# A change to a kernel

A Trainium2 kernel in raw Bass. Each change is traced through the code before it is run; then its result is given, and at the end why.

## The inputs

From the reference program:

~~~python
kernel_name = 'mk_xattn_ffn_d1_seqx_r2_95a615'
~~~

The reference program's inputs, by name, type and shape:

~~~text
x: float32 [1, 4096, 512]
ctx_1024: float32 [1, 3202, 512]
L0_xattn_Wq: float32 [512, 512]
L0_xattn_bq: float32 [512]
L0_xattn_Wk: float32 [512, 512]
L0_xattn_bk: float32 [512]
L0_xattn_Wv: float32 [512, 512]
L0_xattn_bv: float32 [512]
L0_xattn_Wo: float32 [512, 512]
L0_xattn_bo: float32 [512]
L0_ffn_W_enc: float32 [512, 1024]
L0_ffn_b_enc: float32 [1024]
L0_ffn_W_s2c: float32 [1024, 64]
L0_ffn_b_s2c: float32 [64]
L0_ffn_Wr: float32 [64, 8]
L0_ffn_br: float32 [8]
L0_ffn_W1: float32 [8, 64, 512]
L0_ffn_b1: float32 [8, 512]
L0_ffn_W2: float32 [8, 512, 64]
L0_ffn_b2: float32 [8, 64]
L0_ffn_W_c2s: float32 [64, 1024]
L0_ffn_b_c2s: float32 [1024]
L0_ffn_W_dec: float32 [1024, 512]
L0_ffn_b_dec: float32 [512]
L0_ffn_ln_g: float32 [512]
L0_ffn_ln_b: float32 [512]
~~~

## The kernel

This version passes the check below. Parts that the changes do not touch are left out, as marked.

~~~python
from contextlib import ExitStack
import concourse.bass as bass
from concourse import mybir
F32 = mybir.dt.float32
F32R = mybir.dt.float32r
BF16 = mybir.dt.bfloat16
ALU = mybir.AluOpType
ACT = mybir.ActivationFunctionType
AX_X = mybir.AxisListType.X
P = 128
BLK = 512
NQ = 4096
NK = 3202
NK_PAD = 3584
D = 512
DC = D // P
H = 16
HD = 32
HG = P // HD
NG = H // HG
SCALE = HD ** -0.5
EPS = 1e-5
QB = NQ // BLK
KB = NK_PAD // BLK
KT = -(-NK // P)
# ... lines 26 to 28 left out
FC = FH // P
M = 64
E = 8
EH = 512
EC = EH // P
def as_f32(ap):
    return ap.bitcast(F32)
def hold(eng, sem, value, passed):
    eng.wait_ge(sem, value)
    eng.sem_inc(passed, 1)
class Tools:
    def __init__(self, nc, ctx):
        self.nc, self.ctx = nc, ctx
    def sb(self, name, shape, dt=F32):
        return self.ctx.enter_context(self.nc.sbuf_tensor(name, shape, dt))
    def banks(self, n, name):
        return [self.ctx.enter_context(self.nc.psum_tensor(f"{name}{i}", [P, BLK], F32)) for i in range(n)]
    def sem(self, name):
        return self.ctx.enter_context(self.nc.semaphore(name))
def project_keys_values(nc, ctxT, wkT, wvT, bk, bv, kT_hi, kT_lo, v_dram):
    ctx = ExitStack()
    with ctx:
# ... lines 51 to 60 left out
        bank = t.banks(4, "kv_bank")
        passed = t.sem("kv_bias_loaded_sp_passed")
# ... lines 63 to 69 left out
        bank_free = t.sem("kv_bank_free")
# ... lines 71 to 80 left out
        with nc.Block() as block:
# ... lines 82 to 116 left out
                def body(b, u, before, more):
                    for n in range(DC):
                        act.wait_ge(job_done, JOBS * b + n + 1)
                        if n == 0:
                            act.wait_ge(bias_loaded, 32)
                            act.wait_ge(k_stored[u], 32 * before)
                        act.activation(k_hi[:, u, n], bank[n][:, :], ACT.Identity, bias=bk_col[:, n:n + 1]).then_inc(k_hi_ready, 1)
                    if more:
                        act.wait_ge(c_loaded[1 - u], 16 * (before + 1 + u))
                        for c in range(DC):
                            act.activation(c_hi[:, 1 - u, c], c_in[:, 1 - u, c], ACT.Copy).then_inc(c_hi_ready, 1)
                blocks(act, body)
            @block.vector
            def _(dve):
                dve.sem_inc(bank_free, 4)
                for w, (hi, lo) in enumerate(((wk_hi, wk_lo), (wv_hi, wv_lo))):
                    dve.wait_ge(w_hi_ready, w + 1)
                    dve.tensor_tensor(lo[:, :, :], w_in[:, w], as_f32(hi[:, :, :]), ALU.subtract).then_inc(w_lo_ready, 1)
                    if w == 0:
                        for c in range(DC):
                            dve.wait_ge(c_hi_ready, c + 1)
                            dve.tensor_tensor(c_lo[:, 0, c], c_in[:, 0, c], as_f32(c_hi[:, 0, c]), ALU.subtract).then_inc(c_lo_ready, 1)
                def body(b, u, before, more):
                    dve.wait_ge(bias_loaded, 32)
                    for n in range(DC):
                        dve.wait_ge(k_hi_ready, DC * b + n + 1)
                        dve.scalar_tensor_tensor(k_lo[:, u, n], bank[n][:, :], bk_col[:, n:n + 1], as_f32(k_hi[:, u, n]),
                                                 ALU.add, ALU.subtract).then_inc(bank_free, 1)
                    for n in range(DC):
                        dve.wait_ge(job_done, JOBS * b + DC + n + 1)
                        if n == 0:
                            dve.wait_ge(v_stored[u], 16 * before)
                        dve.tensor_tensor(v_out[:, u, n], bank[n][:, :], bv_all[:, :], ALU.add).then_inc(bank_free, 1)
                        if more:
                            dve.wait_ge(c_hi_ready, DC * (b + 1) + n + 1)
                            dve.tensor_tensor(c_lo[:, 1 - u, n], c_in[:, 1 - u, n], as_f32(c_hi[:, 1 - u, n]),
                                              ALU.subtract).then_inc(c_lo_ready, 1)
                blocks(dve, body)
            @block.tensor
            def _(pe):
                pe.wait_ge(w_lo_ready, 1)
                def body(b, u, before, more):
                    pe.wait_ge(c_lo_ready, DC * (b + 1))
                    for n in range(JOBS):
                        pe.wait_ge(bank_free, JOBS * b + n + 1)
                        if n == DC:
                            pe.wait_ge(w_lo_ready, 2)
                        first = True
                        for c in range(DC):
                            if n < DC:
                                cols = slice(n * P, (n + 1) * P)
                                terms = [(wk_hi[:, c, cols], c_hi[:, u, c]), (wk_hi[:, c, cols], c_lo[:, u, c]),
                                         (wk_lo[:, c, cols], c_hi[:, u, c])]
                            else:
                                cols = slice((n - DC) * P, (n - DC + 1) * P)
                                terms = [(c_hi[:, u, c, cols], wv_hi[:, c]), (c_hi[:, u, c, cols], wv_lo[:, c]),
                                         (c_lo[:, u, c, cols], wv_hi[:, c])]
                            for k, (lhsT, rhs) in enumerate(terms):
                                mm = pe.matmul(bank[n % DC][:, :], lhsT, rhs, start=first, stop=(c == DC - 1 and k == 2))
                                first = False
                        mm.then_inc(job_done, 1)
                blocks(pe, body)
def project_queries(nc, x, wqT, bq, ident, neg_half, eps, qT_hi, qT_lo):
    ctx = ExitStack()
    with ctx:
# ... lines 182 to 193 left out
        bank = t.banks(4, "q_bank")
        tbank = t.banks(4, "q_tbank")
        passed = t.sem("q_bias_loaded_sp_passed")
# ... lines 197 to 214 left out
        with nc.Block() as block:
            @block.sync
            def _(sp):
# ... lines 218 to 223 left out
                def first(b, u, before):
# ... lines 225 to 227 left out
            def _(pool):
# ... lines 229 to 234 left out
                def process(b, u, before, prepare_next):
                    if prepare_next:
                        prepare_next()
                    cols = bass.ds(b * BLK, BLK)
                    pool.wait_ge(q_lo_ready, 4 + DC * (b + 1))
                    pool.dma_start(qT_hi[:, cols].rearrange("(c p) n -> p c n", p=P), as_f32(q_hi[:, u])).then_inc(q_stored[u], 16)
                    pool.dma_start(qT_lo[:, cols].rearrange("(c p) n -> p c n", p=P), as_f32(q_lo[:, u])).then_inc(q_stored[u], 16)
# ... lines 242 to 245 left out
            def _(act):
# ... lines 247 to 252 left out
                def process(b, u, before, prepare_next):
                    for n in range(DC):
# ... lines 255 to 260 left out
                        act.activation(q_hi[:, u, n], bank[n][:, :], ACT.Identity, bias=bq_col[:, n:n + 1]).then_inc(q_hi_ready, 1)
                blocks(act, prepare, process)
            @block.vector
            def _(dve):
                def normalise_stats(b, u):
                    for k in range(4):
                        dve.bn_stats(stats[:, u, k], x_in[:, u, k]).then_inc(stats_ready, 1)
                    hold(dve, stats_ready, 4 * (b + 1), passed_dve)
                    for k in range(4):
                        dve.bn_aggr(mean_var[:, u, k], stats[:, u, k]).then_inc(mv_ready, 1)
                def normalise(b, u):
                    dve.wait_ge(rstd_ready, b + 1)
                    for k in range(4):
                        dve.tensor_scalar(xn[:, u, k], x_in[:, u, k], mean_var[:, u, k, 0:1], rstd[:, u, k:k + 1],
                                          ALU.subtract, ALU.mult).then_inc(xn_ready, 1)
                def low_parts(b, u):
                    for c in range(DC):
                        dve.wait_ge(xT_hi_ready, DC * b + c + 1)
                        dve.tensor_tensor(xT_lo[:, u, c], tbank[c][:, :], as_f32(xT_hi[:, u, c]), ALU.subtract).then_inc(xT_lo_ready, 1)
                def q_low(b, u, n):
                    dve.wait_ge(q_hi_ready, DC * b + n + 1)
                    dve.scalar_tensor_tensor(q_lo[:, u, n], bank[n][:, :], bq_col[:, n:n + 1], as_f32(q_hi[:, u, n]),
                                             ALU.add, ALU.subtract).then_inc(q_lo_ready, 1)
                def first(b, u, before):
                    dve.sem_inc(q_lo_ready, 4)
                    dve.wait_ge(x_loaded[0], 16)
                    normalise_stats(0, 0)
                    normalise(0, 0)
                    low_parts(0, 0)
                    dve.wait_ge(w_hi_ready, 1)
                    dve.tensor_tensor(wq_lo[:, :, :], w_in[:, :, :], as_f32(wq_hi[:, :, :]), ALU.subtract).then_inc(w_lo_ready, 1)
                    dve.wait_ge(bias_loaded, 16)
                def process(b, u, before, prepare_next):
# ... lines 294 to 297 left out
                    if prepare_next:
                        normalise(b + 1, 1 - u)
# ... lines 300 to 304 left out
                blocks(dve, first, process)
            @block.tensor
            def _(pe):
                def prepare(b, u, before):
                    pe.wait_ge(xn_ready, 4 * (b + 1))
                    pe.wait_ge(xT_lo_ready, DC * b)
                    for c in range(DC):
                        for k in range(4):
                            mm = pe.transpose(tbank[c][:, k * P:(k + 1) * P], xn[:, u, k, c * P:(c + 1) * P], ident[:, :])
                        mm.then_inc(xT_done, 1)
                def process(b, u, before, prepare_next):
                    for n in range(DC):
                        if n == 2 and prepare_next:
                            prepare_next()
                        if n == 0:
                            pe.wait_ge(xT_lo_ready, DC * (b + 1))
                            pe.wait_ge(w_lo_ready, 1)
                        pe.wait_ge(q_lo_ready, DC * b + n + 1)
                        for c in range(DC):
                            cols = slice(n * P, (n + 1) * P)
                            for k, (w, xx) in enumerate(((wq_hi, xT_hi), (wq_hi, xT_lo), (wq_lo, xT_hi))):
                                mm = pe.matmul(bank[n][:, :], w[:, c, cols], xx[:, u, c],
                                               start=(c == 0 and k == 0), stop=(c == DC - 1 and k == 2))
                        mm.then_inc(job_done, 1)
                blocks(pe, prepare, process)
# ... lines 330 to 336 stand in the diff
    return min(j + 1, KB)
STEPS = [(j, kt) for j in range(QB) for kt in range(key_tiles(j))]
# ... lines 339 to 345 stand in the diff
PO_BEFORE = [sum(pool_adds(j, kt) for j, kt in STEPS[:s]) for s in range(ST + 1)]
def max_units(j):
    units = []
    for r in range(4):
        seen = min((4 * j + r + 1) * P, NK)
        for h in range(HG):
            for c in range(key_chunks(j)):
                n = min(BLK, seen - c * BLK)
                first_masked = (4 * j + r) * P - c * BLK
                masked = min(P, n - first_masked) if first_masked < n else 0
                units.append((r, h, c, n, first_masked, masked))
    return units
# ... lines 358 to 368 stand in the diff
        t = Tools(nc, ctx)
        k_sb = t.sb("k_sb", [P, HG, KT * P], F32R)
        v_sb = t.sb("v_sb", [P, KT, P])
        q_sb = [t.sb(f"q_sb{i}", [P, HG, BLK], F32R) for i in range(QBUFS)]
        pT = t.sb("pT", [P, SLOTS, HG, BLK])
        ones = t.sb("ones", [P, HD])
        part_sum = t.sb("part_sum", [P, 2, HG, BLK])
        row_max = t.sb("row_max", [P, 2, 4, HG, KB])
        neg_max = t.sb("neg_max", [P, 4, HG])
# ... lines 378 to 389 stand in the diff
        v_loaded = [t.sem(f"v_loaded{c}") for c in range(KB)]
        unit_done, unit_max = t.sem("unit_done"), t.sem("unit_max")
        neg_ready = t.sem("neg_ready")
        maxT_done, max_rows = t.sem("maxT_done"), t.sem("max_rows")
        s_done = t.sem("s_done")
        exp_done = t.sem("exp_done")
        p_used = t.sem("p_used")
        pool_added = t.sem("pool_added")
# ... lines 398 to 488 stand in the diff
            def _(dve):
# ... lines 490 to 602 stand in the diff
                        if pool_sums(j, kt):
# ... lines 604 to 641 stand in the diff
        t = Tools(nc, ctx)
        w_in = t.sb("o_w_in", [P, DC, D])
        wo_hi, wo_lo = t.sb("wo_hi", [P, DC, D], F32R), t.sb("wo_lo", [P, DC, D], F32R)
        bo_all = t.sb("bo_all", [P, D])
        a_in = t.sb("a_in", [P, 2, DC, BLK])
        a_hi, a_lo = t.sb("a_hi", [P, 2, DC, BLK], F32R), t.sb("a_lo", [P, 2, DC, BLK], F32R)
        x_in = t.sb("o_x_in", [P, 2, 4, D])
        x1 = t.sb("x1", [P, 2, 4, D])
        xn = t.sb("o_xn", [P, 2, 4, D])
        stats = t.sb("o_stats", [P, 2, 4, 6])
        mean_var = t.sb("o_mean_var", [P, 2, 4, 2])
# ... lines 653 to 655 left out
        bank, tbank = t.banks(4, "o_job_bank"), t.banks(4, "o_tbank")
        passed = t.sem("wo_loaded_sp_passed")
# ... lines 658 to 670 left out
        def blocks(eng, ahead, process, behind):
            ahead(0, 0, 0)
            ahead(1, 1, 0)
            process(0, 0, 0)
            with eng.Fori(0, PAIRS) as i:
                for k in (1, 2):
                    u = k % 2
                    ahead(2 * i + k + 1, 1 - u, i + 1)
# ... lines 679 to 685 left out
        with nc.Block() as block:
            @block.sync
            def _(sp):
                sp.dma_start(w_in[:, :, :], woT.rearrange("(c p) n -> p c n", p=P)).then_inc(w_loaded, 16)
                sp.dma_start(bo_all[:, :], bo.partition_broadcast(P)).then_inc(bias_loaded, 16)
                def store(b, u, before):
                    rows = bass.ds(b * BLK, BLK)
                    hold(sp, x1_ready, 4 * (b + 1), passed)
                    sp.dma_start(x1_dram[rows, :].rearrange("(t p) n -> p t n", p=P), x1[:, u]).then_inc(x1_stored[u], 16)
                def store_t(b, u, before):
                    cols = bass.ds(b * BLK, BLK)
                    hold(sp, t_lo_ready, DC * (b + 1), passed)
                    sp.dma_start(xT_hi[:, cols].rearrange("(c p) n -> p c n", p=P), as_f32(t_hi[:, :, :])).then_inc(t_stored, 16)
                    sp.dma_start(xT_lo[:, cols].rearrange("(c p) n -> p c n", p=P), as_f32(t_lo[:, :, :])).then_inc(t_stored, 16)
                def load(b, u, before):
                    hold(sp, a_lo_ready, DC * (b - 1) if not isinstance(b, int) else DC * max(0, b - 1), passed)
                    hold(sp, x1_ready, 4 * (b - 1) if not isinstance(b, int) else 4 * max(0, b - 1), passed)
                    cols = bass.ds(b * BLK, BLK)
# ... lines 704 to 706 left out
                for u in range(2):
                    hold(sp, x1_stored[u], 16 * (QB // 2), passed)
                hold(sp, t_stored, 32 * QB, passed)
            @block.scalar
            def _(act):
                act.wait_ge(w_loaded, 16)
                act.activation(wo_hi[:, :, :], w_in[:, :, :], ACT.Copy).then_inc(w_hi_ready, 1)
                def split(b, u, before):
                    act.wait_ge(a_loaded[u], 16 * (before + 1))
                    act.wait_ge(job_done, 4 * (b - 1) if not isinstance(b, int) else 0)
# ... lines 717 to 725 left out
            def _(pool):
                pool.wait_ge(bias_loaded, 16)
                def split(b, u, before):
                    for c in range(DC):
                        pool.wait_ge(a_hi_ready, DC * b + c + 1)
                        pool.tensor_tensor(a_lo[:, u, c], a_in[:, u, c], as_f32(a_hi[:, u, c]), ALU.subtract).then_inc(a_lo_ready, 1)
# ... lines 732 to 734 left out
                def invert(b, u, before):
                    pool.wait_ge(mv_ready, 4 * (b + 1))
                    pool.tensor_tensor(var_eps[:, u], mean_var[:, u, :, 1], eps[:, :], ALU.add).then_inc(eps_ready, 1)
                    pool.wait_ge(eps_ready, b + 1)
                    pool.tensor_tensor(rstd[:, u], var_eps[:, u], neg_half[:, 0:4], ALU.pow).then_inc(rstd_ready, 1)
                blocks(pool, split, invert, nothing)
            @block.vector
            def _(dve):
                dve.wait_ge(w_hi_ready, 1)
                dve.tensor_tensor(wo_lo[:, :, :], w_in[:, :, :], as_f32(wo_hi[:, :, :]), ALU.subtract).then_inc(w_lo_ready, 1)
                def residual(b, u, before):
                    dve.wait_ge(x1_stored[u], 16 * before)
                    for k in range(4):
                        dve.wait_ge(job_done, 4 * b + k + 1)
                        dve.wait_ge(xb_ready, 4 * b + k + 1)
                        dve.tensor_tensor(x1[:, u, k], bank[k][:, :], x_in[:, u, k], ALU.add).then_inc(x1_ready, 1)
# ... lines 751 to 760 left out
                def normalise(b, u):
                    dve.wait_ge(rstd_ready, b + 1)
                    for k in range(4):
                        dve.tensor_scalar(xn[:, u, k], x1[:, u, k], mean_var[:, u, k, 0:1], rstd[:, u, k:k + 1],
                                          ALU.subtract, ALU.mult).then_inc(xn_ready, 1)
                def behind(b, u, before):
                    for c in range(DC):
                        dve.wait_ge(t_hi_ready, DC * b + c + 1)
                        dve.tensor_tensor(t_lo[:, c], tbank[c][:, :], as_f32(t_hi[:, c]), ALU.subtract).then_inc(t_lo_ready, 1)
# ... lines 770 to 773 left out
            def _(pe):
                pe.wait_ge(w_lo_ready, 1)
                def project(b, u, before):
                    for n in range(4):
# ... lines 778 to 780 left out
                        rows = slice(n * P, (n + 1) * P)
                        for c in range(DC):
                            for k, (a, w) in enumerate(((a_hi, wo_hi), (a_hi, wo_lo), (a_lo, wo_hi))):
                                mm = pe.matmul(bank[n][:, :], a[:, u, c, rows], w[:, c], start=(c == 0 and k == 0),
                                               stop=(c == DC - 1 and k == 2))
                        mm.then_inc(job_done, 1)
                def transpose(b, u, before):
                    pe.wait_ge(xn_ready, 4 * (b + 1))
                    pe.wait_ge(t_lo_ready, DC * b)
                    for c in range(DC):
                        for k in range(4):
                            mm = pe.transpose(tbank[c][:, k * P:(k + 1) * P], xn[:, u, k, c * P:(c + 1) * P], ident[:, :])
                        mm.then_inc(t_done, 1)
# ... lines 794 to 799 left out
JOB_GATE = [FC + GATE_AT + p for p in range(PAIR)]
JOB_C2S = [FC + E * EC + PAIR + m for m in range(FC)]
assert JOBS % RING == 0
def feed_forward(nc, xT_hi, xT_lo, x1_dram, w, ident, neg_half, eps, out):
    ctx = ExitStack()
# ... lines 805 to 900 left out
        passed = t.sem("f_x1_loaded_sp_passed")
# ... lines 902 to 933 left out
                def body(b, u, before):
                    pool.wait_ge(x1_loaded, 16 * (b + 1))
                    for k in range(4):
                        pool.tensor_tensor(xb[:, k], xb[:, k], lnb_all[:, :], ALU.add).then_inc(xb_ready, 1)
                    pool.wait_ge(dist_ready, b + 1)
                    pool.tensor_tensor(expd[:, :, :], base_e[:, :, :], logits[:, :, :], ALU.pow).then_inc(expd_ready, 1)
                    pool.wait_ge(mv_ready, 4 * (b + 1))
                    pool.tensor_tensor(var_eps[:, :], mean_var[:, :, 1], eps[:, :], ALU.add).then_inc(eps_ready, 1)
                    pool.wait_ge(eps_ready, b + 1)
                    pool.tensor_tensor(rstd[:, :], var_eps[:, :], neg_half[:, 0:4], ALU.pow).then_inc(rstd_ready, 1)
                    pool.wait_ge(out_ready, 4 * (b + 1))
                    pool.dma_start(out[bass.ds(b * BLK, BLK), :].rearrange("(t p) n -> p t n", p=P), y[:, :, :]).then_inc(out_stored, 16)
# ... lines 946 to 1158 left out
    ctx = ExitStack()
# ... lines 1160 to 1163 left out
        kT_hi, kT_lo = scratch("kT_hi", (D, NK_PAD), F32), scratch("kT_lo", (D, NK_PAD), F32)
        v_dram = scratch("v_dram", (NK_PAD, D), F32)
        qT_hi, qT_lo = scratch("qT_hi", (D, NQ), F32), scratch("qT_lo", (D, NQ), F32)
# ... lines 1167 to 1169 left out
        ident, ident_b = t.sb("ident", [P, P]), t.sb("ident_b", [P, P], BF16)
        mask, maskT = t.sb("mask", [P, P], BF16), t.sb("maskT", [P, P], BF16)
# ... lines 1172 to 1223 left out
~~~

## The check

Each version is built for the chip and then run in the instruction-level simulator with its race detector on. The run must end, and the outputs must be finite and agree with the reference within bounds. A version can fail by a data race, a semaphore race, a deadlock, NaN or inf, wrong values, a read of memory that it has not written, or a refusal by the build. The simulator fills memory that was never written with NaN and refuses most reads of bytes that still belong to an earlier tile.

## Change 1, to the kernel above

~~~diff
--- before.py
+++ after.py
@@ -330,7 +330,8 @@
 R_HI, R_MID, R_LO, R_MAX = 0, HD, 2 * HD, 3 * HD
 R_END = R_MAX + 2 * HG
 SLOTS = 4
-QBUFS = 3
+QBUFS = 4
+S_RING, M_RING = 3, 3
 def key_tiles(j):
     return min(4 * j + 4, KT)
 def key_chunks(j):
@@ -339,7 +340,9 @@
 ST = len(STEPS)
 FIRST_STEP = [STEPS.index((j, 0)) for j in range(QB)] + [ST]
 def pool_sums(j, kt):
-    return j > 0 and kt % 3 != 2 and kt < key_tiles(j) - 2
+    if j == 0 or kt >= key_tiles(j) - 2:
+        return False
+    return kt % 3 != 2 if j < QB - 1 else kt % 2 == 1 or kt == 0
 def pool_adds(j, kt):
     return pool_sums(j, kt) and kt != 0
 PO = sum(pool_adds(j, kt) for j, kt in STEPS)
@@ -358,11 +361,62 @@
 UNITS = [max_units(j) for j in range(QB)]
 NU = sum(map(len, UNITS))
 UNITS_BEFORE = [sum(map(len, UNITS[:j])) for j in range(QB + 1)]
-def spread(j):
-    n = len(UNITS[j + 1]) if j + 1 < QB else 0
-    quarters = 4 * (key_tiles(j) - 2)
-    return [[n * (4 * s + k + 1) // quarters - n * (4 * s + k) // quarters if s < key_tiles(j) - 2 else 0
-             for k in range(4)] for s in range(key_tiles(j))]
+def max_jobs():
+    jobs, late = [], []
+    for j in range(QB):
+        for i in range(len(UNITS[j])):
+            jobs.append((j, i))
+            if i == 2 and late:
+                jobs.append((late.pop(), None))
+        late.append(j)
+    return jobs + [(late.pop(), None)]
+MAX_JOBS = max_jobs()
+LEAD_BLOCKS = 3
+FIRST_LEAD = MAX_JOBS.index((0, None)) + 1
+LEAD = MAX_JOBS.index((LEAD_BLOCKS - 1, None)) + 1
+T_SCORES, T_VALUES, T_UNIT_APART = 217, 1040, 400
+def plan(first, last):
+    t, at = 0, []
+    for j, kt in STEPS:
+        width = BLK - max(0, kt - 4 * j) * P
+        at.append([])
+        for piece in range(6):
+            at[-1].append(t)
+            if piece < 4:
+                t += T_SCORES * width // BLK
+            elif piece == 4 or not pool_sums(j, kt):
+                t += T_VALUES
+    jobs = []
+    for q in range(FIRST_LEAD if first else LEAD, len(MAX_JOBS)):
+        j = MAX_JOBS[q][0]
+        release = at[min(FIRST_STEP[j - QBUFS + 1] + 3, ST - 1)][0] if j >= QBUFS else 0
+        if j == QBUFS - 1:
+            release = at[3][0]
+        jobs.append((0, q, release, at[max(0, FIRST_STEP[j] - 2)][0]))
+    if not last:
+        for q in range(LEAD):
+            j = MAX_JOBS[q][0]
+            jobs.append((1, q, at[FIRST_STEP[QB - 1] + min(4 * j + 8, key_tiles(QB - 1) - 1)][0], t))
+    begin = 0
+    when = [begin + (t - begin) * n / len(jobs) for n in range(len(jobs))]
+    nxt = t + T_UNIT_APART
+    for n in reversed(range(len(jobs))):
+        when[n] = nxt = min(when[n], jobs[n][3], nxt - T_UNIT_APART)
+    for n in range(len(jobs)):
+        when[n] = max(when[n], jobs[n][2], when[n - 1] if n else 0)
+    n, steps = 0, []
+    for s in range(ST):
+        steps.append([])
+        for piece in range(6):
+            steps[-1].append([])
+            while n < len(jobs) and (when[n] <= at[s][piece] or (s == ST - 1 and piece == 5)):
+                steps[-1][-1].append(jobs[n][:2])
+                n += 1
+    return steps
+PLANS = {(first, last): plan(first, last) for first, last in ((True, False), (False, False), (False, True))}
+def reach(eng, sem, n):
+    if not isinstance(n, int) or n > 0:
+        eng.wait_ge(sem, n)
 def attend(nc, qT_hi, qT_lo, kT_hi, kT_lo, v_dram, aT, ident_b, mask, maskT, head_rows):
     ctx = ExitStack()
     with ctx:
@@ -378,12 +432,10 @@
         neg_parts = t.sb("neg_parts", [P, 4, HG, 2], BF16)
         o_sb, den_sb = t.sb("o_sb", [P, 2, BLK]), t.sb("den_sb", [P, 2, BLK])
         rden, a_out = t.sb("rden", [P, BLK]), t.sb("a_out", [P, 2, BLK])
-        s_bank = ctx.enter_context(nc.psum_tensor("s_bank", [P, HG, BLK], F32))
-        m_bank = t.banks(2, "m_bank")
+        s_bank, m_bank = t.banks(S_RING, "s_bank"), t.banks(M_RING, "m_bank")
         [o_bank] = t.banks(1, "o_bank")
         [den_bank] = t.banks(1, "den_bank")
-        passed = t.sem("att_const_ready_sp_passed")
-        passed_pe = t.sem("att_pe_passed")
+        passed, passed_pe = t.sem("att_sp_passed"), t.sem("att_pe_passed")
         const_ready = t.sem("att_const_ready")
         q_loaded = [t.sem(f"q_loaded{i}") for i in range(QBUFS)]
         k_loaded = [t.sem(f"k_loaded{c}") for c in range(KB)]
@@ -398,91 +450,116 @@
         block_done, block_copied = t.sem("block_done"), t.sem("block_copied")
         rden_ready, a_ready = t.sem("rden_ready"), t.sem("a_ready")
         a_stored = [t.sem("a_stored0"), t.sem("a_stored1")]
-        q_uses = [len([j for j in range(QB) if j % QBUFS == i]) for i in range(QBUFS)]
+        TILES = HG * ST
+        def groups(eng, body):
+            body(0, True, False)
+            with eng.Fori(1, NG - 1) as g:
+                body(g, False, False)
+            body(NG - 1, False, True)
         with nc.Block() as block:
             @block.sync
             def _(sp):
-                with sp.Fori(0, NG) as g:
-                    def load_q(j):
-                        buf = j % QBUFS
-                        prev = j - QBUFS if j >= QBUFS else max(i for i in range(QB) if i % QBUFS == buf)
-                        last = FIRST_STEP[prev + 1] + (ST if j >= QBUFS else 0)
-                        hold(sp, s_done, 2 * ST * g + 2 * last, passed)
-                        for row, src in ((R_HI, qT_hi), (R_MID, qT_lo), (R_LO, qT_hi)):
-                            sp.dma_start(as_f32(q_sb[buf][row:row + HD, :, :]),
-                                         src[bass.ds(g * P, P), j * BLK:(j + 1) * BLK].rearrange("(h d) n -> d h n", d=HD)
-                                         ).then_inc(q_loaded[buf], 16)
-                    load_q(0)
-                    for c in range(KB):
-                        n = min(BLK, KT * P - c * BLK)
-                        last = FIRST_STEP[QB - 1] + min(4 * c + 4, KT)
-                        hold(sp, s_done, 2 * ST * g + 2 * last, passed)
-                        for row, src in ((R_HI, kT_hi), (R_MID, kT_hi), (R_LO, kT_lo)):
-                            sp.dma_start(as_f32(k_sb[row:row + HD, :, c * BLK:c * BLK + n]),
-                                         src[bass.ds(g * P, P), c * BLK:c * BLK + n].rearrange("(h d) n -> d h n", d=HD)
-                                         ).then_inc(k_loaded[c], 16)
-                        hold(sp, p_used, ST * g + last, passed)
-                        sp.dma_start(v_sb[:, 4 * c:4 * c + n // P, :],
-                                     v_dram[c * BLK:c * BLK + n, bass.ds(g * P, P)].rearrange("(t p) n -> p t n", p=P)
-                                     ).then_inc(v_loaded[c], 16)
-                        if c == 0:
-                            load_q(2)
-                    load_q(1)
+                def hold_for(sem, n):
+                    if not isinstance(n, int) or n > 0:
+                        hold(sp, sem, n, passed)
+                def load_q(g, j):
+                    for row, src in ((R_HI, qT_hi), (R_MID, qT_lo), (R_LO, qT_hi)):
+                        sp.dma_start(as_f32(q_sb[j % QBUFS][row:row + HD, :, :]),
+                                     src[bass.ds(g * P, P), j * BLK:(j + 1) * BLK].rearrange("(h d) n -> d h n", d=HD)
+                                     ).then_inc(q_loaded[j % QBUFS], 16)
+                def load_k(g, c):
+                    n = min(BLK, KT * P - c * BLK)
+                    for row, src in ((R_HI, kT_hi), (R_MID, kT_hi), (R_LO, kT_lo)):
+                        sp.dma_start(as_f32(k_sb[row:row + HD, :, c * BLK:c * BLK + n]),
+                                     src[bass.ds(g * P, P), c * BLK:c * BLK + n].rearrange("(h d) n -> d h n", d=HD)
+                                     ).then_inc(k_loaded[c], 16)
+                def load_v(g, c):
+                    n = min(BLK, KT * P - c * BLK)
+                    sp.dma_start(v_sb[:, 4 * c:4 * c + n // P, :],
+                                 v_dram[c * BLK:c * BLK + n, bass.ds(g * P, P)].rearrange("(t p) n -> p t n", p=P)
+                                 ).then_inc(v_loaded[c], 16)
+                def body(g, first, last):
+                    if first:
+                        for c in range(KB):
+                            if c < QBUFS:
+                                load_q(0, c)
+                            load_k(0, c)
+                            load_v(0, c)
+                    else:
+                        hold_for(s_done, TILES * g)
+                        load_q(g, QBUFS - 1)
                     for j in range(QBUFS, QB):
-                        load_q(j)
+                        hold_for(s_done, TILES * g + HG * FIRST_STEP[j - QBUFS + 1])
+                        load_q(g, j)
+                    if not last:
+                        for c in range(KB):
+                            if c < QBUFS - 1:
+                                hold_for(s_done, TILES * g + HG * FIRST_STEP[c + QBUFS + 1])
+                                load_q(g + 1, c)
+                            through = FIRST_STEP[QB - 1] + min(4 * c + 4, KT)
+                            hold_for(s_done, TILES * g + HG * through)
+                            load_k(g + 1, c)
+                            hold_for(p_used, ST * g + through)
+                            load_v(g + 1, c)
+                groups(sp, body)
             @block.gpsimd
             def _(pool):
                 pool.memset(ones[:, :], 1.0).then_inc(const_ready, 1)
-                with pool.Fori(0, NG) as g:
+                def body(g, first, last):
                     for s, (j, kt) in enumerate(STEPS):
                         if not pool_adds(j, kt):
                             continue
                         if kt == 1:
-                            pool.wait_ge(block_done, (QB - 1) * g + max(0, j - 2))
-                        pool.wait_ge(exp_done, 2 * ST * g + 2 * (s + 1))
-                        pool.wait_ge(pool_added, PO * g + PO_BEFORE[s])
+                            reach(pool, block_done, (QB - 1) * g + max(0, j - 2))
+                        reach(pool, exp_done, TILES * g + HG * (s + 1))
+                        reach(pool, pool_added, PO * g + PO_BEFORE[s])
                         q0 = max(0, kt - 4 * j) * P
                         total = part_sum[:, j % 2, :, q0:]
                         pool.tensor_tensor(total, pT[:, (s - 1) % SLOTS, :, q0:] if kt == 1 else total,
                                            pT[:, s % SLOTS, :, q0:], ALU.add).then_inc(pool_added, 1)
+                groups(pool, body)
             @block.scalar
             def _(act):
-                with act.Fori(0, NG) as g:
+                def body(g, first, last):
                     def copy_block(j):
                         if j == 0:
-                            act.wait_ge(p_used, ST * g + ST + key_tiles(0))
+                            reach(act, p_used, ST * g + key_tiles(0))
                         else:
-                            act.wait_ge(block_done, (QB - 1) * g + j)
-                        act.wait_ge(a_ready, QB * g + max(0, j - 1))
+                            reach(act, block_done, (QB - 1) * g + j)
+                        reach(act, a_ready, QB * g + j - 1)
                         act.activation(o_sb[:, j % 2], o_bank[:, :], ACT.Copy).then_inc(block_copied, 1)
                         act.activation(den_sb[:, j % 2], den_bank[:, :], ACT.Copy).then_inc(block_copied, 1)
                     def store_block(j):
-                        act.wait_ge(a_ready, QB * g + j + 1)
+                        reach(act, a_ready, QB * g + j + 1)
                         act.dma_start(aT[bass.ds(g * P, P), j * BLK:(j + 1) * BLK], a_out[:, j % 2]).then_inc(a_stored[j % 2], 16)
-                    def max_to_rows(j):
-                        act.wait_ge(maxT_done, QB * g + j + 1)
+                    def max_to_rows(ahead, j):
+                        reach(act, maxT_done, QB * (g + ahead) + j + 1)
                         rows = slice(R_MAX, R_END)
-                        n = UNITS_BEFORE[j + 1] + j
-                        src = m_bank[n % 2][rows, :].unsqueeze(1).to_broadcast([R_END - R_MAX, HG, BLK])
+                        bank = m_bank[MAX_JOBS.index((j, None)) % M_RING]
+                        src = bank[rows, :].unsqueeze(1).to_broadcast([R_END - R_MAX, HG, BLK])
                         act.activation(q_sb[j % QBUFS][rows, :, :], src, ACT.Copy).then_inc(max_rows, 1)
-                    max_to_rows(0)
+                    steps = PLANS[first, last]
+                    if first:
+                        max_to_rows(0, 0)
                     for s, (j, kt) in enumerate(STEPS):
                         q0 = max(0, kt - 4 * j) * P
                         rows = P if kt < KT - 1 else K_LAST
-                        act.wait_ge(p_used, ST * g + ST + s + 1 - SLOTS)
-                        act.wait_ge(pool_added, PO * g + (PO_BEFORE[s - SLOTS + 1 + (STEPS[s - SLOTS][1] == 0)] if s >= SLOTS else 0))
-                        for p in range(2):
-                            act.wait_ge(s_done, 2 * ST * g + 2 * ST + 2 * s + p + 1)
-                            act.activation(pT[0:rows, s % SLOTS, 2 * p:2 * p + 2, q0:], s_bank[0:rows, 2 * p:2 * p + 2, q0:],
+                        reach(act, p_used, ST * g + s + 1 - SLOTS)
+                        reach(act, pool_added, PO * g + (PO_BEFORE[s - SLOTS + 1 + (STEPS[s - SLOTS][1] == 0)] if s >= SLOTS else 0))
+                        for h in range(HG):
+                            reach(act, s_done, TILES * g + HG * s + h + 1)
+                            act.activation(pT[0:rows, s % SLOTS, h, q0:], s_bank[(HG * s + h) % S_RING][0:rows, q0:],
                                            ACT.Exp, scale=SCALE).then_inc(exp_done, 1)
                         if kt == 0 and j > 0:
                             copy_block(j - 1)
                         if kt == 7:
                             store_block(j - 1)
-                        if kt == key_tiles(j) - 2 and j + 1 < QB:
-                            max_to_rows(j + 1)
+                        for ahead, q in sum(steps[s], []):
+                            if MAX_JOBS[q][1] is None:
+                                max_to_rows(ahead, MAX_JOBS[q][0])
                     copy_block(QB - 1)
                     store_block(QB - 1)
+                groups(act, body)
                 for i in range(2):
                     act.wait_ge(a_stored[i], 16 * NG * QB // 2)
             @block.vector
@@ -490,113 +567,117 @@
                 for h in range(HG):
                     dve.tensor_copy(k_sb[R_MAX:R_END, h, :], head_rows[R_MAX:R_END, h:h + 1].to_broadcast([R_END - R_MAX, KT * P])
                                     ).then_inc(const_ready, 1)
-                with dve.Fori(0, NG) as g:
-                    def take_max(j, i):
+                def body(g, first, last):
+                    def take_max(ahead, q):
+                        j, i = MAX_JOBS[q]
+                        if i is None:
+                            return
                         r, h, c, n, _, _ = UNITS[j][i]
-                        k = UNITS_BEFORE[j] + i
-                        dve.wait_ge(unit_done, NU * g + k + 1)
-                        dve.tensor_reduce(row_max[:, j % 2, r, h, c:c + 1], m_bank[(k + j) % 2][:, 0:n], AX_X, ALU.max
+                        reach(dve, unit_done, NU * (g + ahead) + UNITS_BEFORE[j] + i + 1)
+                        dve.tensor_reduce(row_max[:, j % 2, r, h, c:c + 1], m_bank[q % M_RING][:, 0:n], AX_X, ALU.max
                                           ).then_inc(unit_max, 1)
-                    def negate(j):
-                        dve.wait_ge(unit_max, NU * g + UNITS_BEFORE[j + 1])
+                        if i == len(UNITS[j]) - 1:
+                            negate(ahead, j)
+                    def negate(ahead, j):
+                        before = QB * (g + ahead) + j
+                        reach(dve, unit_max, NU * (g + ahead) + UNITS_BEFORE[j + 1])
                         dve.tensor_reduce(neg_max[:, :, :], row_max[:, j % 2, :, :, 0:key_chunks(j)], AX_X, ALU.max,
                                           negate=True).then_inc(neg_ready, 1)
-                        dve.wait_ge(neg_ready, 3 * QB * g + 3 * j + 1)
-                        dve.wait_ge(maxT_done, QB * g + j)
+                        reach(dve, neg_ready, 3 * before + 1)
+                        reach(dve, maxT_done, before)
                         dve.tensor_copy(neg_parts[:, :, :, 0], neg_max[:, :, :]).then_inc(neg_ready, 1)
-                        dve.wait_ge(neg_ready, 3 * QB * g + 3 * j + 2)
+                        reach(dve, neg_ready, 3 * before + 2)
                         dve.tensor_tensor(neg_parts[:, :, :, 1], neg_max[:, :, :], neg_parts[:, :, :, 0], ALU.subtract
                                           ).then_inc(neg_ready, 1)
                     def invert(j, quarter):
                         if quarter == 0:
-                            dve.wait_ge(block_copied, 2 * QB * g + 2 * j + 2)
+                            reach(dve, block_copied, 2 * (QB * g + j + 1))
                         cols = slice(quarter * P, (quarter + 1) * P)
                         dve.reciprocal(rden[:, cols], den_sb[:, j % 2, cols]).then_inc(rden_ready, 1)
                     def normalise(j):
-                        dve.wait_ge(rden_ready, 4 * (QB * g + j + 1))
-                        dve.wait_ge(a_stored[j % 2], 16 * (QB // 2 * g + j // 2))
+                        reach(dve, rden_ready, 4 * (QB * g + j + 1))
+                        reach(dve, a_stored[j % 2], 16 * (QB // 2 * g + j // 2))
                         dve.tensor_tensor(a_out[:, j % 2], o_sb[:, j % 2], rden[:, :], ALU.mult).then_inc(a_ready, 1)
-                    for i in range(len(UNITS[0])):
-                        take_max(0, i)
-                    negate(0)
-                    for j in range(QB):
-                        at = 0
-                        plan = spread(j)
-                        for kt in range(key_tiles(j)):
-                            for n in plan[kt]:
-                                for _ in range(n):
-                                    take_max(j + 1, at)
-                                    at += 1
-                            if j > 0 and kt < 4:
-                                invert(j - 1, kt)
-                            if j > 0 and kt == 4:
-                                normalise(j - 1)
-                            if kt == key_tiles(j) - 3 and j + 1 < QB:
-                                negate(j + 1)
+                    if first:
+                        for q in range(FIRST_LEAD):
+                            take_max(0, q)
+                    steps = PLANS[first, last]
+                    for s, (j, kt) in enumerate(STEPS):
+                        for ahead, q in sum(steps[s], []):
+                            take_max(ahead, q)
+                        if j > 0 and 0 < kt < 5:
+                            invert(j - 1, kt - 1)
+                        if j > 0 and kt == 5:
+                            normalise(j - 1)
                     for quarter in range(4):
                         invert(QB - 1, quarter)
                     normalise(QB - 1)
+                groups(dve, body)
             @block.tensor
             def _(pe):
-                pe.sem_inc(s_done, 2 * ST)
-                pe.sem_inc(p_used, ST)
                 pe.wait_ge(const_ready, 1 + HG)
-                with pe.Fori(0, NG) as g:
-                    def bank_free(n):
-                        if n < 2:
-                            pe.wait_ge(unit_max, NU * g)
-                            pe.wait_ge(max_rows, QB * g)
+                def body(g, first, last):
+                    def bank_free(ahead, q):
+                        if q < M_RING:
+                            reach(pe, unit_max, NU * (g + ahead))
+                            reach(pe, max_rows, QB * (g + ahead))
                             return
-                        k, j = n - 2, 0
-                        while k > UNITS_BEFORE[j + 1] + j:
-                            j += 1
-                        if k == UNITS_BEFORE[j + 1] + j:
-                            pe.wait_ge(max_rows, QB * g + j + 1)
+                        j, i = MAX_JOBS[q - M_RING]
+                        if i is None:
+                            reach(pe, max_rows, QB * (g + ahead) + j + 1)
                         else:
-                            pe.wait_ge(unit_max, NU * g + k - j + 1)
-                    def unit(j, i):
+                            reach(pe, unit_max, NU * (g + ahead) + UNITS_BEFORE[j] + i + 1)
+                    def job(ahead, q):
+                        j, i = MAX_JOBS[q]
+                        if i is None:
+                            transpose_max(ahead, q, j)
+                        else:
+                            unit(ahead, q, j, i)
+                    def unit(ahead, q, j, i):
                         r, h, c, n, first_masked, masked = UNITS[j][i]
-                        k = UNITS_BEFORE[j] + i + j
                         if i == 0:
-                            pe.wait_ge(q_loaded[j % QBUFS], 48 * (q_uses[j % QBUFS] * g + j // QBUFS + 1))
+                            reach(pe, q_loaded[j % QBUFS], 48 * (QB // QBUFS * (g + ahead) + j // QBUFS + 1))
                         if c == j and r == 0 and h == 0:
-                            pe.wait_ge(k_loaded[c], 48 * (g + 1))
-                        bank_free(k)
-                        out = m_bank[k % 2]
+                            reach(pe, k_loaded[c], 48 * (g + ahead + 1))
+                        bank_free(ahead, q)
+                        out = m_bank[q % M_RING]
                         mm = pe.matmul(out[:, 0:n], q_sb[j % QBUFS][0:R_MAX, h, r * P:(r + 1) * P],
                                        k_sb[0:R_MAX, h, c * BLK:c * BLK + n], start=True, stop=not masked)
                         if masked:
                             mm = pe.matmul(out[:, first_masked:n], ident_b[:, :], mask[:, 0:masked], start=False, stop=True)
                         mm.then_inc(unit_done, 1)
-                    def transpose_max(j):
-                        pe.wait_ge(neg_ready, 3 * (QB * g + j + 1))
-                        n = UNITS_BEFORE[j + 1] + j
-                        bank_free(n)
+                    def transpose_max(ahead, q, j):
+                        reach(pe, neg_ready, 3 * (QB * (g + ahead) + j + 1))
+                        bank_free(ahead, q)
                         for r in range(4):
-                            mm = pe.matmul(m_bank[n % 2][R_MAX:R_END, r * P:(r + 1) * P],
+                            mm = pe.matmul(m_bank[q % M_RING][R_MAX:R_END, r * P:(r + 1) * P],
                                            neg_parts[:, r].rearrange("p h k -> p (h k)"), ident_b[:, :], start=True, stop=True)
                         mm.then_inc(maxT_done, 1)
-                    def scores(s, p):
+                    def scores(s, h):
                         j, kt = STEPS[s]
                         q0 = max(0, kt - 4 * j) * P
-                        if p == 0 and kt == 0:
-                            pe.wait_ge(max_rows, QB * g + j + 1)
-                        pe.wait_ge(exp_done, 2 * ST * g + (2 * s + p - 1 if s else 0))
-                        for h in (2 * p, 2 * p + 1):
-                            mm = pe.matmul(s_bank[:, h, q0:], k_sb[0:R_END, h, kt * P:(kt + 1) * P],
-                                           q_sb[j % QBUFS][0:R_END, h, q0:], start=True, stop=kt < 4 * j)
-                            if kt >= 4 * j:
-                                mm = pe.matmul(s_bank[:, h, q0:q0 + P], ident_b[:, :], maskT[:, :], start=False, stop=True)
+                        if h == 0 and kt == 0:
+                            reach(pe, max_rows, QB * g + j + 1)
+                        n = HG * s + h
+                        reach(pe, exp_done, TILES * g + max(0, n - S_RING + 1))
+                        out = s_bank[n % S_RING]
+                        mm = pe.matmul(out[:, q0:], k_sb[0:R_END, h, kt * P:(kt + 1) * P],
+                                       q_sb[j % QBUFS][0:R_END, h, q0:], start=True, stop=kt < 4 * j)
+                        if kt >= 4 * j:
+                            mm = pe.matmul(out[:, q0:q0 + P], ident_b[:, :], maskT[:, :], start=False, stop=True)
                         mm.then_inc(s_done, 1)
                     def weigh_values(s):
                         j, kt = STEPS[s]
                         q0 = max(0, kt - 4 * j) * P
                         rows = P if kt < KT - 1 else K_LAST
-                        hold(pe, exp_done, 2 * ST * g + 2 * (s + 1), passed_pe)
+                        if kt < KT - 1:
+                            reach(pe, exp_done, TILES * g + HG * (s + 1))
+                        else:
+                            hold(pe, exp_done, TILES * g + HG * (s + 1), passed_pe)
                         if kt % 4 == 0 and kt // 4 == j:
-                            pe.wait_ge(v_loaded[j], 16 * (g + 1))
+                            reach(pe, v_loaded[j], 16 * (g + 1))
                         if kt == 0:
-                            pe.wait_ge(block_copied, 2 * (QB * g + j))
+                            reach(pe, block_copied, 2 * (QB * g + j))
                         for h in range(HG):
                             mm = pe.matmul(o_bank[h * HD:(h + 1) * HD, q0:], v_sb[0:rows, kt, h * HD:(h + 1) * HD],
                                            pT[0:rows, s % SLOTS, h, q0:], start=kt == 0, stop=kt == key_tiles(j) - 1)
@@ -604,38 +685,36 @@
                             mm.then_inc(p_used, 1)
                     def denominators(s):
                         j, kt = STEPS[s]
-                        last = kt == key_tiles(j) - 1
+                        last_tile = kt == key_tiles(j) - 1
                         if not pool_sums(j, kt):
                             q0 = max(0, kt - 4 * j) * P
                             rows = P if kt < KT - 1 else K_LAST
                             for h in range(HG):
                                 mm = pe.matmul(den_bank[h * HD:(h + 1) * HD, q0:], ones[0:rows, :], pT[0:rows, s % SLOTS, h, q0:],
-                                               start=kt == (2 if j else 0), stop=j == 0 and last)
+                                               start=kt == (2 if j else 0), stop=j == 0 and last_tile)
                             mm.then_inc(p_used, 1)
-                        if last and j > 0:
-                            pe.wait_ge(pool_added, PO * g + PO_BEFORE[s + 1])
+                        if last_tile and j > 0:
+                            reach(pe, pool_added, PO * g + PO_BEFORE[s + 1])
                             for h in range(HG):
                                 mm = pe.matmul(den_bank[h * HD:(h + 1) * HD, :], ones[:, :], part_sum[:, j % 2, h], start=False, stop=True)
                             mm.then_inc(block_done, 1)
-                    for i in range(len(UNITS[0])):
-                        unit(0, i)
-                    transpose_max(0)
-                    for j in range(QB):
-                        at = 0
-                        plan = spread(j)
-                        for kt in range(key_tiles(j)):
-                            s = FIRST_STEP[j] + kt
-                            work = [lambda: scores(s, 0), lambda: scores(s, 1), lambda: s and weigh_values(s - 1),
-                                    lambda: s and denominators(s - 1)]
-                            if kt == key_tiles(j) - 2 and j + 1 < QB:
-                                transpose_max(j + 1)
-                            for do, n in zip(work, plan[kt]):
-                                do()
-                                for _ in range(n):
-                                    unit(j + 1, at)
-                                    at += 1
+                    if first:
+                        for q in range(FIRST_LEAD):
+                            job(0, q)
+                    steps = PLANS[first, last]
+                    for s in range(ST):
+                        for piece in range(6):
+                            for ahead, q in steps[s][piece]:
+                                job(ahead, q)
+                            if piece < HG:
+                                scores(s, piece)
+                            elif s and piece == HG:
+                                weigh_values(s - 1)
+                            elif s:
+                                denominators(s - 1)
                     weigh_values(ST - 1)
                     denominators(ST - 1)
+                groups(pe, body)
 def project_output(nc, x, aT, woT, bo, ident, neg_half, eps, x1_dram, xT_hi, xT_lo):
     ctx = ExitStack()
     with ctx:
~~~

### Trace

1. The diff in order, no judgement:
 - Constants: `QBUFS` 3 to 4; new `S_RING, M_RING = 3, 3`.
 - `pool_sums`: a new rule for j = 7.
 - `spread` gives way to `max_jobs`, `plan`, `PLANS`, `reach`; `LEAD_BLOCKS = 3`.
 - PSUM: `s_bank` becomes 3 one-bank tensors, `m_bank` 3; `o_bank` and `den_bank` stay.
 - `groups`: body 0, a Fori over 1..2, body 3. `s_done` and `p_used` lose their seeds.
 - SP: q, k and v of group g+1 are loaded inside group g, except q block 3.
 - Pool, ACT, DVE: waits rewritten with `reach`; exp per head; max jobs taken from the plan.
 - PE: `job`, `unit`, `transpose_max`, one-bank `scores`, `weigh_values` with `reach`, a new loop of six pieces per step.

2. Numbers. KT = ceil(3202/128) = 26. `key_tiles` gives 4, 8, 12, 16, 20, 24, 26, 26, so ST = 136 and FIRST_STEP = 0, 4, 12, 24, 40, 60, 84, 110, 136. HG = 4, so TILES = 544. NG = 4.

3. Space. PSUM: 3 + 3 + 1 + 1 = 8 banks, which is exactly what the Trainium skill's PSUM page gives. SBUF grows by one q buffer of 4·512·4 = 8 KiB per partition; the printed tensors of `attend` come to about 164 KiB, well below the 208 KiB usable. This closes.

4. `pool_sums` for j = 7. Pooled are kt = 0 and odd kt up to 23. Is the den bank started by its first matmul? `start=kt == (2 if j else 0)`: kt = 0 and 1 are pooled, kt = 2 is not, so kt = 2 is first. `pool_adds` at kt = 1 reads slots s-1 and s; the next add, kt = 3, reads only slot s and the total. ACT's reuse wait uses `PO_BEFORE[s - SLOTS + 1 + (STEPS[s - SLOTS][1] == 0)]`, which covers the add one step later when the step whose slot is reused has kt = 0. This closes.

5. `p_used` count. `weigh_values(s)` increments when pooled, `denominators(s)` when not: one per step, in step order, 136 per group. Step 135 is (7, 25): kt >= 24, so it is not pooled and its increment sits on `denominators(135)`. ACT waits `ST * g + s + 1 - SLOTS`, which releases the slot of step s-4. Without the seed, `reach` skips values of 0 or less in group 0. This is consistent.

6. Score ring. n = HG·s + h uses bank n % 3 and waits `exp_done >= TILES*g + n - 2`, the exp of tile n-3. Across groups, 544 % 3 = 1, so tile 0 of the next group uses bank 0 while the previous group's last tile, 543, also used bank 543 % 3 = 0. For n = 0 to 2 the wait is `TILES * g + 0`, meaning every exp of the previous group is done. The mismatch in phase is covered.

7. Job list. `max_jobs` puts (j-1, None) after unit (j, 2). Units per block: 16, 32, 48, 64, 80, 96, 112, 112 (taking `key_chunks` as min(j+1, KB), matching the printed return line). The beginning is (0,0)..(0,15), (1,0), (1,1), (1,2), (0,None), so FIRST_LEAD = 20. The entry (2, None) comes after (3,0), (3,1), (3,2). LEAD is `MAX_JOBS.index((2, None)) + 1` = 96 + 3 + 3 = 102. The lead therefore holds three units of block 3.

8. Where the lead runs. In `plan(first, False)`, `for q in range(LEAD)` appends (1, q, ...), so (1, (3,0)) is in the plan of group g on behalf of group g+1. The fallback `s == ST - 1 and piece == 5` places every remaining job at the latest there. On PE, jobs of piece 5 of step 135 come before `denominators(s - 1)`, that is `denominators(134)`; only after the loop come `weigh_values(ST - 1)` and `denominators(ST - 1)`.

9. What unit (3,0) needs. i == 0, so it runs `reach(pe, q_loaded[3], 48 * (QB // QBUFS * (g + ahead) + 0 + 1))`. With g = 0, ahead = 1: 48·(2·1 + 1) = 144. Group 0 supplies block 3 (48, the opening loop with c = 3) and block 7 (96 in total). Who supplies the third 48?

10. SP in `body(0, True, False)`: after blocks 4..7, the `not last` loop loads q of g+1 only for `c < QBUFS - 1`, so blocks 0, 1, 2 into buffers 0, 1, 2. Block 3 of group 1 is loaded only in body 1, by `hold_for(s_done, TILES * g)` then `load_q(g, QBUFS - 1)`. No other line increments `q_loaded[3]`.

11. Can SP reach body 1 while PE sits at that unit? The last trip of body 0's loop, c = 6, has through = 110 + min(28, 26) = 136. It does `hold_for(s_done, 544)`, then `hold_for(p_used, 136)` before `load_v(1, 6)`. By step 5, count 136 comes from `denominators(135)`, which PE issues after unit (3,0). SP's wait holds its own stream, so `load_q(1, 3)` behind it does not issue.

12. Cycle: PE at (3,0) waits for `q_loaded[3]` = 144; that waits for SP past `p_used` = 136; that waits for PE's `denominators(135)`, behind (3,0) on PE's in-order stream. Does the exact placement by `when` matter? No: any placement inside `steps` is ahead of `denominators(135)`. Could the load have been early for another reason? Buffer 3 still serves block 7's scores until step 135, and no printed line loads it earlier. The cycle stands on every schedule.

13. Remaining places. `max_to_rows` on ACT runs after all exps of its step, so a transpose early in a step followed three jobs later by a unit before `scores(s, 3)` would also stall through `bank_free`; the plan's spacing decides that, and it would be a hang as well. `copy_block` waits `a_ready >= QB*g + j - 1`, which covers the reader of `o_sb[j % 2]` at block j-2. `part_sum[j % 2]` is reused after `block_done >= j - 2`, the right count. The weigh-values change from `hold` to `reach` drops only the `passed_pe` increment; the wait on all four exps stays.

14. Weighing. Group 0 shows no unordered access in the printed lines. At its end PE and SP block each other for certain, and group 1 never receives q block 3. The forecast is a hang.

Verdict before the run: it deadlocks (chance of passing: 4 in 100).

### Result

The version deadlocked.

~~~text
DeadlockException: Deadlock detected!
simulate(): machine quiescent with 13 timeline(s) still parked — deadlock:
  Core 0: PE waits for SP, SP waits for PE.
  The program has branches, so an instruction said to be still to come may never run.
  Core 0: PE is stuck at I-17457 (EventSemaphore, just before kernel.py:644): q_loaded3 (Sem145) is 96 and must be >= 144. SP I-1733 (DMACopy, kernel.py:467) would add 16, but comes 7 instructions after I-1714, where SP is stuck; 11 more instructions would add to it.
  Core 0: SP is stuck at I-1714 (EventSemaphore, just before kernel.py:478): p_used (Sem167) is 134 and must be >= 136. PE I-17472 (Matmult, kernel.py:693) would add 1, but comes 12 instructi
~~~

## Trying a fix

Steps 8 to 12 found this. q_loaded3 at 96 is blocks 3 and 7 of group 0; the 144 belongs to unit (3,0) run ahead, and SP's 136 to the last p_used hold. The lead must end before any block 3 unit; LEAD_BLOCKS sets that end.

~~~diff
--- before.py
+++ after.py
@@ -372,5 +372,5 @@
     return jobs + [(late.pop(), None)]
 MAX_JOBS = max_jobs()
-LEAD_BLOCKS = 3
+LEAD_BLOCKS = 2
 FIRST_LEAD = MAX_JOBS.index((0, None)) + 1
 LEAD = MAX_JOBS.index((LEAD_BLOCKS - 1, None)) + 1
~~~

LEAD becomes 53, ending at (1, None), so run-ahead units use only q blocks 0 to 2, which SP loads ahead. Block 3 is first needed inside its own group, after SP's holds can pass. Later groups must now place 45 more units of block 2; by count (2, None) lands at step 10, and its bank's next job comes after that step's scores. The risk is a fault in groups 1 to 3, which never ran. Chance of passing: 80 in 100.

The patched version passed the check.

The run confirms the cause and that `LEAD_BLOCKS = 2` cures it: all four groups finish. It was not run on a chip. The order needed is kept and none is added. Given up is part of the run-ahead: `LEAD` falls from 102 to 53, so 49 jobs return to their own group. One place still rests on the plan's spacing: `max_to_rows` runs after all exps of its step. Passing shows that this plan does not stall there, not that another would not.

## Why change 1 failed

The deciding rule comes from the code: a wait cannot be met by an increment that stands behind another wait needing the waiter's own later work. A chip would hang too, since these are the program's own semaphore waits on separate in-order instruction streams.

Before the change, every unit of a group ran in that group's own trip, and SP issued all q loads of the group in the same trip. No unit waited for a load that stood in the next trip.

The trace in hindsight. The forecast was right. Steps 9 to 12 decided it; steps 9, 11 and 12 hold.

Step 1 is false in "except q block 3": q blocks 4 to 7 of a group are also loaded in that group's own body, by `for j in range(QBUFS, QB)`. The forecast does not rest on it.

Step 3 is false in "come to about 164 KiB": the printed tensors sum to 163,968 bytes, about 160 KiB. The conclusion that they fit stands.

Step 7 took `key_chunks` from its printed line, `return min(j + 1, KB)`; the result bears out that unit (3,0) is in the lead.

Step 10 is false in "No other line increments `q_loaded[3]`": `for j in range(QBUFS, QB)` loads block 7 into buffer 3 and increments it too. For group 1 that load comes after `load_q(g, QBUFS - 1)` in the same body, behind the same hold of SP, so the cycle stands.

Step 13 named a second possible hang, ACT's copy of the maxima after all exps of a step. The failing run reached the last step of group 0 without it, and the patched version runs through all groups without it. The patched version keeps that order of ACT's work, so it still depends on where `plan` places the jobs.

To carry over. When work for the next loop trip is moved into the current one, check for each buffer it reads that the load it waits for is not behind a wait that depends on what the engine doing that work issues after it.
